# A change to a kernel

A Trainium2 kernel in raw Bass. Each change is traced through the code before it is run; then its result is given, and at the end why.

## The inputs

From the reference program:

~~~python
kernel_name = 'mk_adaln_ffn_d1_seqx_r4_c2a1fe'
_drawn_inputs = setup_inputs
def setup_inputs(seed: int=0):
    np.random.seed(seed)
    _w = jnp.asarray
    def _rec_inputs():
        import jax
        import jax.numpy as jnp
        _rk = jax.random.key(seed)
        x = -0.000125 + 0.9999 * jax.random.normal(jax.random.fold_in(_rk, 1), (8, 256, 1024), jnp.float32)
        _lenS = 256 - jax.random.randint(jax.random.fold_in(_rk, 7), (8,), 0, max(1, 256 // 4) + 1, jnp.int32)
        _lenS2 = 256 - jax.random.randint(jax.random.fold_in(_rk, 8), (8,), 0, max(1, 256 // 4) + 1, jnp.int32)
        itok_B_0_7 = jax.random.randint(jax.random.fold_in(_rk, 11), (8,), 0, 8, jnp.int32)
        return (x, itok_B_0_7)
    x, itok_B_0_7 = _rec_inputs()
    def _L0_cond_setup():
        import jax, jax.numpy as jnp
        import numpy as np
        TOP_K = 2
        LANG_BIAS = 5.0
        SCALING = 32.0 / 16.0
        LANGUAGE_PAD_ID = -1
        key = jax.random.key(seed)
        ks = jax.random.split(key, 6)
        B, T, D, O, E, R = (4, 512, 1024, 1024, 8, 16)
        x = jax.random.normal(ks[0], (B, T, D), dtype=jnp.float32)
        language_ids = jax.random.randint(ks[1], (B,), 0, E).astype(jnp.int64)
        W = jax.random.normal(ks[2], (O, D), dtype=jnp.float32) * (1.0 / np.sqrt(D))
        Wr = jax.random.normal(ks[3], (E, D), dtype=jnp.float32) * (1.0 / np.sqrt(D))
        A = jax.random.normal(ks[4], (E, R, D), dtype=jnp.float32) * (1.0 / np.sqrt(D))
        Bm = jax.random.normal(ks[5], (O, R), dtype=jnp.float32) * 0.0
        Bm = jnp.broadcast_to(Bm, (E, O, R)) + jax.random.normal(ks[5], (E, O, R), dtype=jnp.float32) * 0.02
        return {'x': x, 'language_ids': language_ids, 'W': W, 'Wr': Wr, 'A': A, 'B': Bm}
    _L0_cond_all = _L0_cond_setup()
    _L0_cond_in = {k: v for k, v in _L0_cond_all.items() if k in ('W', 'Wr', 'A', 'B')}
    del _L0_cond_all
    def _L0_ffn_setup():
        import jax, jax.numpy as jnp
        import numpy as np
        HD, M = (1024, 3584)
        key = jax.random.key(seed)
        k_x, k_g, k_u, k_d = jax.random.split(key, 4)
        scale = 1.0 / np.sqrt(HD)
        x = jax.random.normal(k_x, (4, 512, HD), dtype=jnp.float16)
        W_gate = jax.random.normal(k_g, (M, HD), dtype=jnp.float16) * jnp.float16(scale)
        W_up = jax.random.normal(k_u, (M, HD), dtype=jnp.float16) * jnp.float16(scale)
        W_down = jax.random.normal(k_d, (HD, M), dtype=jnp.float16) * jnp.float16(1.0 / np.sqrt(M))
        return {'x': x, 'W_gate': W_gate, 'W_up': W_up, 'W_down': W_down}
    _L0_ffn_all = _L0_ffn_setup()
    _L0_ffn_in = {k: v for k, v in _L0_ffn_all.items() if k in ('W_gate', 'W_up', 'W_down')}
    del _L0_ffn_all
    return {'x': x, 'itok_B_0_7': itok_B_0_7, 'L0_cond_W': _L0_cond_in['W'], 'L0_cond_Wr': _L0_cond_in['Wr'], 'L0_cond_A': _L0_cond_in['A'], 'L0_cond_B': _L0_cond_in['B'], 'L0_ffn_W_gate': _L0_ffn_in['W_gate'], 'L0_ffn_W_up': _L0_ffn_in['W_up'], 'L0_ffn_W_down': _L0_ffn_in['W_down']}
def setup_inputs(seed=0):
    import zlib
    import numpy as np
    out = dict(_drawn_inputs(seed))
    spreads = {}
    factors = {'L0_cond_Wr': 4.671}
    for name, (base, spread) in spreads.items():
        noise = np.random.default_rng([zlib.crc32(name.encode()), seed]).standard_normal(out[name].shape)
        drawn = base * np.exp(spread * noise) if base else spread * noise
        out[name] = jnp.asarray(drawn.astype(out[name].dtype))
    for name, factor in factors.items():
        out[name] = (out[name] * factor).astype(out[name].dtype)
    return out
~~~

## The kernel

This version passes the check below. Parts that the changes do not touch are left out, as marked.

~~~python
from contextlib import ExitStack
import concourse.bass as bass
from concourse import mybir
P = 128
BANK = 512
T = 512
TT = T // P
ALU = mybir.AluOpType
ACT = mybir.ActivationFunctionType
AX = mybir.AxisListType
F32 = mybir.dt.float32
F32R = mybir.dt.float32r
F16 = mybir.dt.float16
# ... lines 14 to 20 left out
EXP_BIAS = 127
Y_TOP = 14
LO_SHIFT = 2.0 ** 11
# ... lines 24 to 30 stand in the diff
HALF = T // 2
XR = 2
OUT = 3
SETS = 4
KB = 1024
def adaln_ffn(nc, xT, ids, W, WrT, AT, BT, Wg, Wu, Wd, outT):
    NB, _, KC, _ = xT.shape
    OC = W.shape[0]
    MC = Wg.shape[0]
    NBATCH = ids.shape[1]
    ER = AT.shape[2]
    E = WrT.shape[2]
    R = ER // E
    TILES = NB * TT
    PER_BATCH = TILES // NBATCH
    RC = ER + E
    K = KC * P
# ... lines 48 to 55 stand in the diff
        def sb(name, kb, shape, dt):
            return nc.alloc_sbuf_tensor_at(name, shape, dt, offset=base_at + int(kb * KB))
        def sem(name):
# ... lines 59 to 64 stand in the diff
        x1_hi = sb("x1_hi", 8, [P, KC, T], F32R)
        x1_raw = sb("x1_raw", 24, [P, KC, T], F32)
        x1_lo = sb("x1_lo", 24, [P, KC, T], F32R)
# ... lines 68 to 70 left out
        wr_raw = sb("wr_raw", 66, [P, KC, E], F32)
        y_raw = sb("y_raw", 66, [P, KC, T], F32)
        sg = sb("sg", 78, [P, SG, T], F32)
# ... lines 74 to 86 stand in the diff
        mix_a = sb("mix_a", 164, [P, 2, 2, KC // 2, P], F16)
        mix_c = sb("mix_c", 168, [P, 2, 3, KC // 2, P], F16)
        m1 = sb("m1", 174, [P, 3, HALF], F32)
# ... lines 90 to 119 left out
        sc = sb("sc", 205.5, [P, NB, 8], F32)
        d_x0 = [sem(f"d_x0_{k}") for k in range(KC)]
        d_x, d_x1 = sem("d_x"), sem("d_x1")
        d_w = [sem(f"d_w{i}") for i in range(W_SLOTS)]
# ... lines 124 to 130 stand in the diff
        d_xr = [sem(f"d_xr{i}") for i in range(XR)]
        d_out = [sem(f"d_out{i}") for i in range(OUT)]
        s_zero, s_ident, s_experts, s_idle = sem("s_zero"), sem("s_ident"), sem("s_experts"), sem("s_idle")
        s_chain = sem("s_chain")
        s_arhi, s_arlo, s_bthi, s_btlo = sem("s_arhi"), sem("s_arlo"), sem("s_bthi"), sem("s_btlo")
        s_xhi, s_xlo, s_whi, s_wlo = sem("s_xhi"), sem("s_xlo"), sem("s_whi"), sem("s_wlo")
        s_w0hi, s_w0lo, s_x1hi, s_x1lo = sem("s_w0hi"), sem("s_w0lo"), sem("s_x1hi"), sem("s_x1lo")
        s_route, s_rl, s_diff, s_exp = sem("s_route"), sem("s_rl"), sem("s_diff"), sem("s_exp")
        s_hg, s_tr, s_hth, s_htl = sem("s_hg"), sem("s_tr"), sem("s_hth"), sem("s_htl")
        s_main, s_y, s_yc = sem("s_main"), sem("s_y"), sem("s_yc")
        s_ymax, s_yall, s_ysc, s_yhi, s_ylo = (sem("s_ymax"), sem("s_yall"), sem("s_ysc"), sem("s_yhi"),
                                               sem("s_ylo"))
        s_wred, s_wown, s_wall, s_wsc = sem("s_wred"), sem("s_wown"), sem("s_wall"), sem("s_wsc")
        s_g, s_u, s_sg, s_hf = sem("s_g"), sem("s_u"), sem("s_sg"), sem("s_hf")
        s_half, s_mix, s_sum = sem("s_half"), sem("s_mix"), sem("s_sum")
        s_m12, s_m34, s_m57, s_m6 = sem("s_m12"), sem("s_m34"), sem("s_m57"), sem("s_m6")
# ... lines 147 to 153 stand in the diff
            return 2 * bank_set(MC * b + m // 2 * 2 + side) + m % 2
        def chunks_of(n):
            return n // MC * MC + n % MC // 2 * 2 + 2
        def nth(n):
# ... lines 158 to 168 stand in the diff
            def load_w(b, o):
                if o >= W_SLOTS:
                    sp.wait_ge(s_main, OC * b + o - W_SLOTS + 1)
                elif b:
                    sp.wait_ge(s_main, OC * b)
                sp.dma_start(w_raw[:, o % W_SLOTS, 1], W[o]).then_inc(d_w[o % W_SLOTS], 16)
            def chunks_done(n):
                sp.wait_ge(s_u if n % 2 else s_g, chunks_of(n))
            def load_gu(b, s):
                n = MC * b + s
                slot = n % GU_SLOTS
# ... lines 180 to 188 left out
                src = (Wg, Wu)[s % 2]
                for row in range(2):
                    sp.dma_start(gu_ring[:, slot, row], src[s // 2 * 2 + row]).then_inc(d_gu[slot], 16)
            def store_mixed(s):
                sp.wait_ge(s_mix, s + 1)
                sp.dma_start(mix_dram[s], mixed[:, s % 2]).then_inc(d_mixed[s % 2], 16)
            def load_mix_a(n):
                if n % MC >= 2:
                    sp.wait_ge(s_m12, nth(n - 2))
                sp.dma_start(mix_a[:, n % 2], mix_dram[n % MC, :, 0:2]).then_inc(d_mix_a[n % 2], 16)
            def load_mix_c(n):
# ... lines 200 to 219 stand in the diff
                        sp.wait_ge(d_out[i], 16 * len(range(i, d, OUT)))
            def load_x0(k):
                sp.dma_start(x_raw[:, k], xT[0, :, k]).then_inc(d_x0[k], 16)
# ... lines 223 to 232 left out
            sp.dma_start(x1_raw[:], xT[1]).then_inc(d_x1, 16)
            for o in range(4, OC):
                load_w(0, o)
            for s in range(1, GU_SLOTS):
                load_gu(0, s)
# ... lines 238 to 249 stand in the diff
                        load_gu(b, s + GU_SLOTS)
                    if b and s + 3 < MC:
# ... lines 252 to 286 stand in the diff
            MM = nc.tensor.matmul
            def warm(count):
                pe.wait_ge(s_idle, 1)
                for _ in range(count):
                    MM(banks[:, 7, :], idle[:, 0:P], idle[:], start=True, stop=True)
            def route_step(k, hi, lo):
                for t in range(TT):
                    MM(banks[:, t, 0:2 * RC], hi[:, k, t * P:(t + 1) * P],
                       ar[:, k].rearrange("p a c -> p (a c)"), start=(k == 0), stop=False,
                       skip_group_check=True)
                    mm = MM(banks[:, t, 0:RC], lo[:, k, t * P:(t + 1) * P], ar[:, k, 0],
# ... lines 298 to 369 left out
                    if o >= 3:
                        lora(b, o)
            def unit_free(n):
                b, s = divmod(n, MC)
                if s >= SETS:
# ... lines 375 to 381 stand in the diff
                b, s = divmod(n, MC)
                bank = banks[:, chunk_bank(b, s // 2 * 2 + row, s % 2), :]
                return bank, gu_ring[:, n % GU_SLOTS, row], (s_u if s % 2 else s_g)
            def first_gateup():
                for n in range(MC):
                    pe.wait_ge(d_gu[n % GU_SLOTS], 32 * (n // GU_SLOTS + 1))
                    if n == 0:
                        for k in range(KC):
                            pe.wait_ge(s_ylo, k + 1)
                            for row in range(2):
                                bank, w, done = chunk(n, row, True)
                                MM(bank, w[:, k, :], y_hi[:, k, :], start=(k == 0), stop=False, skip_group_check=True)
                                mm = MM(bank, w[:, k, :], y_lo[:, k, :], start=False, stop=(k == KC - 1),
                                        skip_group_check=True)
# ... lines 396 to 413 left out
            def products_12(n):
                (even, _, _), (odd, _, _) = chunk(n, 0, False), chunk(n, 1, False)
                if n % MC == 0:
                    pe.wait_ge(s_sum, n // MC)
                pe.wait_ge(d_mix_a[n % 2], 16 * ((n - MC) // 2 + 1))
                unit_free(n)
                block(odd, False, mix_a[:, n % 2, 0], y_sum[:, 0], True)
                block(even, False, mix_a[:, n % 2, 1], y_block(0, 0), True).then_inc(s_m12, 1)
            def products_34(n):
                (even, w_even, _), (odd, w_odd, _) = chunk(n, 0, False), chunk(n, 1, False)
                pe.wait_ge(d_gu[n % GU_SLOTS], 32 * (n // GU_SLOTS + 1))
                pe.wait_ge(s_copy, 2 * nth(n))
                block(odd, True, w_odd[:, 0:KC // 2], y_block(0, 1), False)
                block(even, False, w_even[:, KC // 2:KC], y_block(1, 0), False).then_inc(s_m34, 1)
            def products_576(n):
                (even, _, _), (odd, _, _) = chunk(n, 0, False), chunk(n, 1, False)
                pe.wait_ge(d_mix_c[n % 2], 16 * ((n - MC) // 2 + 1))
                pe.wait_ge(s_34, nth(n))
                block(odd, True, mix_c[:, n % 2, 0], y_block(1, 1), False)
                block(odd, False, mix_c[:, n % 2, 1], y_sum[:, 2], False).then_inc(s_m57, 1)
                block(even, True, mix_c[:, n % 2, 2], y_sum[:, 1], False).then_inc(s_m6, 1)
            def product_high(n, row):
# ... lines 436 to 438 left out
                for k in range(KC):
                    mm = MM(bank, w[:, k, :], y_hi[:, k, :], start=False, stop=(k == KC - 1), skip_group_check=True)
                mm.then_inc(done, 1)
            def gateup(b):
                end = MC * (b + 1)
                for n in range(MC * b, end):
                    if n + 1 < end:
                        products_34(n + 1)
                    product_high(n, 0)
                    if n + 2 < end:
                        products_12(n + 2)
# ... lines 450 to 483 stand in the diff
            route(1)
            for b in range(NB):
                if b:
# ... lines 487 to 495 left out
        def _(dve):
            V = nc.vector
            count = [0]
            def step(ins):
                count[0] += 1
                ins.then_inc(s_chain, 1)
                dve.wait_ge(s_chain, count[0])
# ... lines 503 to 513 left out
            def x_low(k):
                dve.wait_ge(s_xhi, k + 1)
                V.tensor_tensor(x_lo[:, k], x_raw[:, k], x_hi[:, k].bitcast(F32), ALU.subtract).then_inc(s_xlo, 1)
# ... lines 517 to 602 left out
            def y_blocks(b):
# ... lines 604 to 610 left out
                step(V.tensor_tensor(y21, y21, y11, ALU.subtract))
                step(V.tensor_scalar(y_sum[:], y_sum[:], 2.0, None, ALU.mult))
                step(V.tensor_scalar(y11, y11, 2.0, None, ALU.mult))
# ... lines 614 to 620 stand in the diff
                dve.wait_ge(s_wall, 1)
                step(V.tensor_scalar(wmax[:, 1:2], wmax[:, 1:2], WMAX_FLOOR, None, ALU.max))
                bits = wmax[:].bitcast(I32)
# ... lines 624 to 641 left out
            def base(b):
                if b == 1:
                    largest_weight()
                    dve.wait_ge(s_hf, MC)
# ... lines 646 to 648 left out
                    route(b)
                turned_low(b)
# ... lines 651 to 656 stand in the diff
                        x1_low(2 * o - 3)
            def weight_sums(s):
                dve.wait_ge(s_half, s + 1)
                if s >= 2:
                    dve.wait_ge(d_mixed[s % 2], 16 * (s // 2))
                even, odd = halved[:, s % 2, 0], halved[:, s % 2, 1]
                a1, a2, b1, b2 = (w[:, i * KC // 2:(i + 1) * KC // 2] for w in (odd, even) for i in range(2))
                out = mixed[:, s % 2]
                V.tensor_tensor(out[:, 0], a1, b2, ALU.add)
                V.tensor_tensor(out[:, 1], b1, b2, ALU.add)
# ... lines 667 to 672 stand in the diff
                V.scalar_tensor_tensor(out=tile, in0=banks[:, chunk_bank(b, m, 1), :], scalar=sc[:, b, 2:3],
                                       in1=sg[:, n % SG, :], op0=ALU.mult, op1=ALU.mult).then_inc(s_hf, 1)
            def first_gateup():
                for s in range(MC):
# ... lines 677 to 680 left out
                    dve.wait_ge(d_gu[s % GU_SLOTS], 32 * (s // GU_SLOTS + 1))
                    V.tensor_reduce(wmax_part[:, s:s + 1],
# ... lines 683 to 688 stand in the diff
                return even[:, 0:HALF], even[:, HALF:T], odd[:, 0:HALF], odd[:, HALF:T]
            def cross_34(n):
                even_1, _, _, odd_2 = halves(n)
                i = n % 2
                dve.wait_ge(s_m34, nth(n))
                dve.wait_ge(s_copy, 2 * nth(n))
                V.tensor_tensor(m32[:, i], odd_2, m32[:, i], ALU.add).then_inc(s_32, 1)
                dve.wait_ge(s_32, nth(n))
                V.tensor_tensor(m45[:, i], even_1, m32[:, i], ALU.add).then_inc(s_34, 1)
            def cross_45(n):
                _, _, _, odd_2 = halves(n)
                i = n % 2
                dve.wait_ge(s_m57, nth(n))
                dve.wait_ge(s_34, nth(n))
                V.tensor_tensor(m45[:, i], m45[:, i], odd_2, ALU.subtract).then_inc(s_45, 1)
            def complete(n, row):
                _, even_2, odd_1, _ = halves(n)
                b, s = divmod(n, MC)
                dve.wait_ge(s_u if s % 2 else s_g, chunks_of(n) - 1 + row)
                if row == 0:
                    dve.wait_ge(s_1236, nth(n))
                    V.tensor_tensor(even_2, even_2, m1[:, n % 3], ALU.add).then_inc(s_fix, 1)
                else:
                    dve.wait_ge(s_45, nth(n))
                    V.tensor_tensor(odd_1, odd_1, m45[:, n % 2], ALU.add).then_inc(s_fix, 1)
                if s % 2:
# ... lines 715 to 721 stand in the diff
                for n in range(MC * b, end):
                    if n + 1 < end:
                        cross_34(n + 1)
                    complete(n, 0)
                    complete(n, 1)
                    if n + 1 < end:
                        cross_45(n + 1)
# ... lines 729 to 753 stand in the diff
            x_low(1)
            ar_low(1)
            x_low(2)
# ... lines 757 to 765 left out
            for b in range(NB):
                if b:
                    gateup(b)
                else:
# ... lines 770 to 776 stand in the diff
            S = nc.scalar
            for i in range(2):
                ks = slice(i * KC // 2, (i + 1) * KC // 2)
# ... lines 780 to 790 left out
            def x_high(b, k):
                if b == 0:
                    act.wait_ge(d_x0[k], 16)
                else:
                    act.wait_ge(d_x, 16 * b)
                    act.wait_ge(s_main, OC * b)
                S.copy(x_hi[:, k], x_raw[:, k]).then_inc(s_xhi, 1)
            def w_high(b, o):
                i = o % W_SLOTS
                act.wait_ge(d_w[i], 16 * w_loads(b, o))
                S.copy(w_hi[:, i, 0], w_raw[:, i, 1]).then_inc(s_whi, 1)
# ... lines 802 to 856 left out
            def settle(b):
                act.wait_ge(s_ysc, 2 * b + 2)
                if b:
                    act.wait_ge(s_u, MC * b)
                for k in range(KC):
                    S.mul(y_hi[:, k, :], y_raw[:, k, :], sc[:, b, 0:1]).then_inc(s_yhi, 1)
            def silu(b, m):
                n = MC * b + m
                if n >= SG:
                    act.wait_ge(s_hf, n - SG + 1)
                S.activation(sg[:, n % SG, :], banks[:, chunk_bank(b, m, 0), :], ACT.Silu,
                             scale=sc[:, b, 1:2]).then_inc(s_sg, 1)
            def halve(s):
                act.wait_ge(d_gu[s % GU_SLOTS], 32 * (s // GU_SLOTS + 1))
                if s >= 2:
# ... lines 872 to 883 stand in the diff
                    if s % 2 == 0:
# ... lines 885 to 890 stand in the diff
                even, odd = (banks[:, chunk_bank(b, s // 2 * 2 + row, s % 2), 0:HALF] for row in range(2))
                act.wait_ge(s_m12, nth(n))
                if nth(n) > 2:
                    act.wait_ge(s_1236, nth(n) - 2)
                    act.wait_ge(s_34, nth(n) - 2)
                if nth(n) > 3:
                    act.wait_ge(s_fix, 2 * nth(n) - 7)
                S.copy(m1[:, n % 3], odd).then_inc(s_copy, 1)
                S.mul(m32[:, n % 2], even, -1.0).then_inc(s_copy, 1)
            def gateup(b):
                end = MC * (b + 1)
                for n in range(MC * b, end):
# ... lines 903 to 908 left out
                    if s % 2 == 0:
                        act.wait_ge(s_fix, 2 * nth(n))
# ... lines 911 to 922 stand in the diff
            ar_high(1)
            x_high(0, 2)
# ... lines 925 to 936 left out
            for b in range(NB):
                if b:
                    gateup(b)
                else:
# ... lines 941 to 949 stand in the diff
            G.memset(ident[:], 0.0).then_inc(s_zero, 1)
            pool.wait_ge(s_zero, 1)
# ... lines 952 to 955 left out
            def x_low(b, k):
                pool.wait_ge(s_xhi, KC * b + k + 1)
                G.tensor_tensor(x_lo[:, k], x_raw[:, k], x_hi[:, k].bitcast(F32), ALU.subtract).then_inc(s_xlo, 1)
            def w_low(b, o):
                c = OC * b + o
                i = o % W_SLOTS
                pool.wait_ge(s_whi, c)
                G.tensor_tensor(w_lo[:, i, 1], w_raw[:, i, 1], w_hi[:, i, 0].bitcast(F32),
                                ALU.subtract).then_inc(s_wlo, 1)
            def settle(b):
                pool.wait_ge(s_ymax, b + 1)
                G.partition_all_reduce(y_max[:, 1:2], y_max[:, 0:1], P, ABSMAX).then_inc(s_yall, 1)
# ... lines 968 to 974 left out
            def cross_1236(n):
                pool.wait_ge(s_32, nth(n))
                pool.wait_ge(s_copy, 2 * nth(n))
                G.tensor_tensor(m1[:, n % 3], m1[:, n % 3], m32[:, n % 2], ALU.add).then_inc(s_1236, 1)
            for b in range(NB):
                for s in range(MC):
# ... lines 981 to 990 stand in the diff
                if b + 1 < NB:
                    for o in range(W_SLOTS, OC):
                        w_low(b + 1, o)
                    settle(b + 1)
def kernel(x, itok_B_0_7, L0_cond_W, L0_cond_Wr, L0_cond_A, L0_cond_B, L0_ffn_W_gate, L0_ffn_W_up,
# ... lines 996 to 1000 left out
    Wg, Wu, Wd = (np.asarray(a) for a in (L0_ffn_W_gate, L0_ffn_W_up, L0_ffn_W_down))
    D = x.shape[-1]
    NB, KC = x.shape[0] * x.shape[1] // T, D // P
    E, R, _ = A.shape
# ... lines 1005 to 1022 left out
    args.append(nc.dram_tensor("outT", (NB, P, KC, T), F32, kind="ExternalOutput").ap())
# ... lines 1024 to 1027 left out
~~~

## The check

Each version is built for the chip and then run in the instruction-level simulator with its race detector on. The run must end, and the outputs must be finite and agree with the reference within bounds. A version can fail by a data race, a semaphore race, a deadlock, NaN or inf, wrong values, a read of memory that it has not written, or a refusal by the build. The simulator fills memory that was never written with NaN and refuses most reads of bytes that still belong to an earlier tile.

## Change 1, to the kernel above

~~~diff
--- before.py
+++ after.py
@@ -24,7 +24,7 @@
 Y_FLOOR = 2.0 ** -60
 WMAX_FLOOR = 2.0 ** -14
 GU_SLOTS = 4
-DOWN_SLOTS = 2
+PIECE_SLOTS = 7
 W_SLOTS = 3
 WORK = 3
 SG = 4
@@ -48,8 +48,19 @@
     K_LOG = K.bit_length() - 1
     assert K == 1 << K_LOG and ER == P and OC == KC and OC == 8 and NB == 4
     C_LOG = Y_TOP + 1 - 2 * (K_LOG + Y_TOP + 2)
-    SPLIT_X = {8 + k: k for k in range(KC)}
-    SPLIT_W = {18 + 3 * i: i for i in range(W_SLOTS)}
+    MH = MC // 2
+    PIECES = (("raw", 0, 0), ("sum", 1), ("sum", 0), ("raw", 1, 1), ("raw", 1, 0), ("raw", 0, 1),
+              ("sum", 2), ("sum", 3), ("sum", 4))
+    NP = len(PIECES)
+    PAIRS = OC // 2
+    BATCH_PIECES = NP * PAIRS
+    FINAL_C1, FINAL_C0, FINAL_A, FINAL_B, FINAL_5, FINAL_7, FINAL_6 = 2, 3, 5, 6, 7, 8, 9
+    SPLIT_X = [{(17 if b == 0 else 8) + k: k for k in range(KC)} for b in range(NB)]
+    SPLIT_W = [{(9 + 2 * i if b == 0 else 18 + 3 * i): i for i in range(W_SLOTS)} for b in range(NB)]
+    LOAD_X = [15 if b == 0 else 4 for b in range(NB)]
+    LOAD_W = [{(6 if b == 0 else 10) + 2 * i: i for i in range(W_SLOTS)} for b in range(NB)]
+    DOWN_SUMS = {3 * q + 3 + j: [(q, c) for c in cs]
+                 for q in range(PAIRS) for j, cs in enumerate(((0, 1), (2, 3), (4,)))}
     with ExitStack() as ctx:
         base_at = (nc.sbuf_base + 31) // 32 * 32
         ctx.enter_context(nc.sbuf_tensor("arena", [P, (206 * KB + 512) // 4], F32))
@@ -59,6 +70,7 @@
             return ctx.enter_context(nc.semaphore(name))
         banks = ctx.enter_context(nc.psum_tensor("banks", [P, 2 * SETS, BANK], F32))
         mix_dram = nc.dram_tensor("mix_dram", [MC, P, 5, KC // 2, P], F16).ap()
+        down_dram = nc.dram_tensor("down_dram", [PAIRS, 5, P, MH, P], F16).ap()
         h = sb("h", 0, [P, MC, 2, T], F16)
         hf = sb("hf", 6, [P, MC, T], F32)
         work = sb("work", 56, [P, WORK, T], F32)
@@ -74,13 +86,19 @@
         x_hi = sb("x_hi", 86, [P, KC, T], F32R)
         x_raw = sb("x_raw", 102, [P, KC, T], F32)
         x_lo = sb("x_lo", 102, [P, KC, T], F32R)
-        down1 = sb("down1", 86, [P, MC, P], F16)
-        xr = sb("xr", 93, [P, XR, T], F32)
-        o_sb = sb("o_sb", 97, [P, OUT, T], F32)
+        wd_half = sb("wd_half", 86, [P, 2, 2, MC, P], F16)
+        wd_sum = (sb("wd_sum0", 114, [P, MH, P], F16), sb("wd_sum1", 200, [P, MH, P], F16))
+        pieces = [sb(f"piece{i}", 135 + 3.5 * i if i < 2 else 86 + 3.5 * (i - 2), [P, MH, P], F16)
+                  for i in range(PIECE_SLOTS)]
+        xr = sb("xr", 103.5, [P, XR, T], F32)
+        o_sb = sb("o_sb", 107.5, [P, OUT, T], F32)
+        h_sum = sb("h_sum", 113.5, [P, 3, MH, HALF], F16)
+        d1 = sb("d1", 200, [P, HALF], F32)
+        d32 = sb("d32", 201, [P, HALF], F32)
+        d45 = sb("d45", 202, [P, HALF], F32)
         w_hi = sb("w_hi", 118, [P, W_SLOTS, 2, KC, P], F32R)
         w_raw = sb("w_raw", 118, [P, W_SLOTS, 2, KC, P], F32)
         w_lo = sb("w_lo", 118, [P, W_SLOTS, 2, KC, P], F32R)
-        down0 = sb("down0", 134, [P, MC, P], F16)
         y_hi = sb("y_hi", 142, [P, KC, T], F16)
         y_lo = sb("y_lo", 150, [P, KC, T], F16)
         y_sum = sb("y_sum", 158, [P, 3, KC // 2, HALF], F16)
@@ -124,7 +142,9 @@
         d_a = [sem(f"d_a{i}") for i in range(2)]
         d_wr, d_bt, d_ids = sem("d_wr"), sem("d_bt"), sem("d_ids")
         d_gu = [sem(f"d_gu{i}") for i in range(GU_SLOTS)]
-        d_down = [sem(f"d_down{i}") for i in range(DOWN_SLOTS)]
+        d_piece = [sem(f"d_piece{i}") for i in range(PIECE_SLOTS)]
+        d_wd = [sem(f"d_wd{i}") for i in range(2)]
+        d_dsum = [sem(f"d_dsum{i}") for i in range(2)]
         d_mixed = [sem(f"d_mixed{i}") for i in range(2)]
         d_mix_a = [sem(f"d_mix_a{i}") for i in range(2)]
         d_mix_c = [sem(f"d_mix_c{i}") for i in range(2)]
@@ -147,7 +167,8 @@
         s_copy, s_32, s_34, s_45, s_1236, s_fix = (sem("s_copy"), sem("s_32"), sem("s_34"), sem("s_45"),
                                                    sem("s_1236"), sem("s_fix"))
         s_rs, s_hhi, s_hlo = sem("s_rs"), sem("s_hhi"), sem("s_hlo")
-        s_dl, s_dh, s_ol, s_o = sem("s_dl"), sem("s_dh"), sem("s_ol"), sem("s_o")
+        s_dhalf, s_dsum, s_hsum, s_piece = sem("s_dhalf"), sem("s_dsum"), sem("s_hsum"), sem("s_piece")
+        s_dcopy, s_d32, s_d34, s_oh, s_o = sem("s_dcopy"), sem("s_d32"), sem("s_d34"), sem("s_oh"), sem("s_o")
         def bank_set(n):
             return (n + 2) % SETS if n < MC else n % SETS
         def chunk_bank(b, m, side):
@@ -158,11 +179,15 @@
             return n - MC + 1
         def w_loads(b, o):
             return len(range(o % W_SLOTS, OC, W_SLOTS)) * b + o // W_SLOTS + 1
-        down_ring = (down0, down1)
+        def piece_loads(b, j):
+            return len(range(j % PIECE_SLOTS, BATCH_PIECES, PIECE_SLOTS)) * b + j // PIECE_SLOTS + 1
+        def pieces_done(b, q, final):
+            return BATCH_PIECES * b + NP * q + final
         def base_bank(o):
             return 4 + o % 4
-        def down_bank(d, part):
-            return 4 + 2 * (d % 2) + part
+        def down_banks(q):
+            i = 4 * (q % 2)
+            return (banks[:, i, :], banks[:, i + 1, :]), (banks[:, i + 2, :], banks[:, i + 3, :])
         block = ctx.enter_context(nc.Block())
         @block.sync
         def _(sp):
@@ -200,20 +225,37 @@
                 if n % MC >= 2:
                     sp.wait_ge(s_m6, nth(n - 2))
                 sp.dma_start(mix_c[:, n % 2], mix_dram[n % MC, :, 2:5]).then_inc(d_mix_c[n % 2], 16)
-            def load_down(b, o):
-                d = OC * b + o
-                if o >= DOWN_SLOTS:
-                    sp.wait_ge(s_dh, d - DOWN_SLOTS + 1)
+            def load_piece(b, j):
+                if j >= PIECE_SLOTS:
+                    sp.wait_ge(s_piece, pieces_done(b, 0, j - PIECE_SLOTS + 1))
                 elif b + 1 < NB:
-                    sp.wait_ge(s_main, OC * (b + 1) + (OC if o else 6))
-                sp.dma_start(down_ring[d % DOWN_SLOTS][:], Wd[o]).then_inc(d_down[d % DOWN_SLOTS], 16)
+                    sp.wait_ge(s_main, OC * (b + 1) + (6 if j < 2 else OC))
+                q, kind = j // NP, PIECES[j % NP]
+                if kind[0] == "raw":
+                    src = Wd[2 * q + kind[1], :, kind[2] * MH:(kind[2] + 1) * MH]
+                else:
+                    src = down_dram[q, kind[1]]
+                sp.dma_start(pieces[j % PIECE_SLOTS][:], src).then_inc(d_piece[j % PIECE_SLOTS], 16)
             def load_xr(d):
                 if d % OC >= XR:
-                    sp.wait_ge(s_ol, d - XR + 1)
-                sp.dma_start(xr[:, d % XR], xT[d // OC, :, d % OC]).then_inc(d_xr[d % XR], 16)
+                    sp.wait_ge(s_oh, d - XR + 1)
+                sp.dma_start(xr[:, d % XR], xT[d // OC, :, d % OC ^ 1]).then_inc(d_xr[d % XR], 16)
             def store(d):
                 sp.wait_ge(s_o, d + 1)
-                sp.dma_start(outT[d // OC, :, d % OC], o_sb[:, d % OUT]).then_inc(d_out[d % OUT], 16)
+                sp.dma_start(outT[d // OC, :, d % OC ^ 1], o_sb[:, d % OUT]).then_inc(d_out[d % OUT], 16)
+            def load_wd(q):
+                if q < 2:
+                    sp.wait_ge(s_main, OC)
+                else:
+                    sp.wait_ge(s_dsum, 5 * (q - 1))
+                for row in range(2):
+                    sp.dma_start(wd_half[:, q % 2, row], Wd[2 * q + row]).then_inc(d_wd[q % 2], 16)
+            def store_down_sum(i):
+                sp.wait_ge(s_dsum, i + 1)
+                sp.dma_start(down_dram[i // 5, i % 5], wd_sum[i % 2][:]).then_inc(d_dsum[i % 2], 16)
+            def down_sums_stored():
+                for i in range(2):
+                    sp.wait_ge(d_dsum[i], 16 * 5 * PAIRS // 2)
             def stored(d):
                 for i in range(OUT):
                     if len(range(i, d, OUT)):
@@ -238,12 +280,20 @@
             for b in range(NB):
                 for s in range(MC):
                     if b + 1 < NB:
-                        if s == 4:
-                            sp.wait_ge(s_main, OC * (b + 1))
-                            stored(OC * b)
+                        if s == LOAD_X[b]:
+                            if b == 0:
+                                sp.wait_ge(s_main, OC)
+                                sp.wait_ge(s_dsum, 5 * PAIRS)
+                                down_sums_stored()
+                            else:
+                                sp.wait_ge(s_piece, BATCH_PIECES * b)
+                                stored(OC * b)
                             sp.dma_start(x_raw[:], xT[b + 1]).then_inc(d_x, 16)
-                        if s in (10, 12, 14):
-                            load_w(b + 1, (s - 10) // 2)
+                        if s in LOAD_W[b]:
+                            load_w(b + 1, LOAD_W[b][s])
+                    if b == 0 and s == 0:
+                        load_wd(0)
+                        load_wd(1)
                     if b and s + 4 < MC:
                         load_mix_a(MC * b + s + 4)
                     if s + GU_SLOTS < MC:
@@ -252,35 +302,43 @@
                         load_mix_c(MC * b + s + 3)
                     if b == 0:
                         store_mixed(s)
+                        for q, c in DOWN_SUMS.get(s, ()):
+                            store_down_sum(5 * q + c)
+                            if c == 4 and q + 2 < PAIRS:
+                                load_wd(q + 2)
                 if b + 1 < NB:
                     for o in range(W_SLOTS, OC):
                         load_w(b + 1, o)
-                load_down(b, 0)
-                load_down(b, 1)
-                load_xr(OC * b)
-                load_xr(OC * b + 1)
-                if b + 1 < NB:
-                    load_gu(b + 1, 0)
-                    sp.wait_ge(s_y, OC * (b + 2))
-                    if b == 0:
-                        for i in range(2):
-                            sp.wait_ge(d_mixed[i], 16 * MC // 2)
-                    for n in range(MC * (b + 1), MC * (b + 1) + 2):
-                        load_mix_a(n)
-                        load_mix_c(n)
-                for o in range(OC):
-                    d = OC * b + o
-                    if o + 2 < OC:
-                        load_down(b, o + 2)
-                    store(d)
-                    if o + 2 < OC:
-                        load_xr(d + 2)
-                    if o < GU_SLOTS - 1 and b + 1 < NB:
-                        load_gu(b + 1, o + 1)
+                for j in range(BATCH_PIECES):
+                    load_piece(b, j)
+                    if j == PIECE_SLOTS - 1:
+                        load_xr(OC * b)
+                        load_xr(OC * b + 1)
+                        if b + 1 < NB:
+                            load_gu(b + 1, 0)
+                    q, i = divmod(j - PIECE_SLOTS, NP)
+                    if q >= 1 and i == 0:
+                        store(OC * b + 2 * q - 2)
+                        store(OC * b + 2 * q - 1)
+                    if 0 <= q < PAIRS - 1 and i == 6:
+                        load_xr(OC * b + 2 * q + 2)
+                        load_xr(OC * b + 2 * q + 3)
+                    if q == 1 and i == 1 and b + 1 < NB:
+                        for s in range(1, GU_SLOTS):
+                            load_gu(b + 1, s)
+                        sp.wait_ge(s_y, OC * (b + 2))
+                        if b == 0:
+                            for k in range(2):
+                                sp.wait_ge(d_mixed[k], 16 * MC // 2)
+                        for n in range(MC * (b + 1), MC * (b + 1) + 2):
+                            load_mix_a(n)
+                            load_mix_c(n)
                 if b + 1 < NB:
                     load_mix_a(MC * (b + 1) + 2)
                     load_mix_a(MC * (b + 1) + 3)
                     load_mix_c(MC * (b + 1) + 2)
+                store(OC * b + OC - 2)
+                store(OC * b + OC - 1)
             stored(OC * NB)
         @block.tensor
         def _(pe):
@@ -375,7 +433,7 @@
                     pe.wait_ge(s_hf if s % 2 else s_sg, chunks_of(n - SETS))
                 elif s >= 2:
                     if b:
-                        pe.wait_ge(s_o, OC * b - 3 + s)
+                        pe.wait_ge(s_o, OC * b)
                     else:
                         pe.wait_ge(s_hg, 2)
             def chunk(n, row, high):
@@ -450,34 +508,71 @@
                     product_high(n, 1)
                     if n + 1 < end:
                         products_576(n + 1)
+            def piece(b, j):
+                pe.wait_ge(d_piece[j % PIECE_SLOTS], 16 * piece_loads(b, j))
+                return pieces[j % PIECE_SLOTS]
+            def down_high(bank, w, half, start):
+                for k in range(MH):
+                    mm = MM(bank, w[:, k, :], h[:, half * MH + k, 0, :], start=(start and k == 0), stop=False,
+                            skip_group_check=True)
+                return mm
+            def down_low(bank, second, w, y, start):
+                at = slice(HALF, T) if second else slice(0, HALF)
+                for k in range(MH):
+                    mm = MM(bank[:, at], w[:, k, :], y[:, k, :], start=(start and k == 0), stop=False,
+                            skip_group_check=True)
+                return mm
             def down(b):
-                for o in range(OC):
-                    d = OC * b + o
-                    slot = d % DOWN_SLOTS
-                    pe.wait_ge(d_down[slot], 16 * (d // DOWN_SLOTS + 1))
-                    for part, done, evac in ((1, s_dl, s_ol), (0, s_dh, s_o)):
-                        bank = banks[:, down_bank(d, 1 - part), :]
-                        if o >= 2:
-                            pe.wait_ge(evac, d - 1)
-                        elif b + 1 < NB:
-                            pe.wait_ge(s_yc, OC * (b + 1) + 4 + 2 * o + (1 - part) + 1)
-                        else:
-                            pe.wait_ge(s_hf if o else s_sg, MC * (b + 1))
-                        for m in range(MC):
-                            if o == 0 and part == 1:
-                                pe.wait_ge(s_hlo, MC * b + m + 1)
-                            mm = MM(bank, down_ring[slot][:, m, :], h[:, m, part, :], start=(m == 0),
-                                    stop=(m == MC - 1))
-                        mm.then_inc(done, 1)
-                    if b + 1 < NB:
-                        n = MC * (b + 1)
-                        if o == 5:
-                            products_12(n)
-                        if o == 6:
-                            products_34(n)
-                            products_12(n + 1)
-                        if o == 7:
-                            products_576(n)
+                h11, h12 = (h[:, 0:MH, 1, j * HALF:(j + 1) * HALF] for j in range(2))
+                h21, h22 = (h[:, MH:MC, 1, j * HALF:(j + 1) * HALF] for j in range(2))
+                for q in range(PAIRS):
+                    n = MC * (b + 1)
+                    ahead = q == PAIRS - 1 and b + 1 < NB
+                    i, j = PAIRS * b + q, NP * q
+                    (even, odd), (even_hi, odd_hi) = down_banks(q)
+                    if q >= 2:
+                        pe.wait_ge(s_o, OC * b + 2 * q - 2)
+                    elif b + 1 == NB:
+                        pe.wait_ge(s_sg, MC * NB - (2 if q == 0 else 0))
+                        pe.wait_ge(s_hf, MC * NB - (2 if q == 0 else 0))
+                    elif q == 1:
+                        pe.wait_ge(s_yc, OC * (b + 2))
+                    w = piece(b, j)
+                    if q == 0:
+                        for k in range(MH):
+                            pe.wait_ge(s_hhi, MC * b + k + 1)
+                            mm = MM(even_hi, w[:, k, :], h[:, k, 0, :], start=(k == 0), stop=False,
+                                    skip_group_check=True)
+                        mm.then_inc(s_piece, 1)
+                        pe.wait_ge(s_hlo, MC * b + MH)
+                    else:
+                        down_high(even_hi, w, 0, True).then_inc(s_piece, 1)
+                    down_low(even, False, piece(b, j + 1), h11, True).then_inc(s_piece, 1)
+                    pe.wait_ge(s_hsum, 5 * b + 1)
+                    down_low(odd, False, piece(b, j + 2), h_sum[:, 0], True).then_inc(s_piece, 1)
+                    if ahead:
+                        products_12(n)
+                    pe.wait_ge(s_hhi, MC * (b + 1))
+                    down_high(odd_hi, piece(b, j + 3), 1, True).then_inc(s_piece, 1)
+                    w = piece(b, j + 4)
+                    down_high(odd_hi, w, 0, False)
+                    if ahead:
+                        products_34(n)
+                        products_12(n + 1)
+                    pe.wait_ge(s_dcopy, 2 * i + 2)
+                    pe.wait_ge(s_hsum, 5 * b + 3)
+                    down_low(odd, True, w, h12, False).then_inc(s_piece, 1)
+                    w = piece(b, j + 5)
+                    down_high(even_hi, w, 1, False)
+                    pe.wait_ge(s_hsum, 5 * b + 5)
+                    down_low(even, False, w, h21, False).then_inc(s_piece, 1)
+                    if ahead:
+                        products_576(n)
+                    pe.wait_ge(s_d32, i + 1)
+                    down_low(odd, True, piece(b, j + 6), h22, False).then_inc(s_piece, 1)
+                    down_low(odd, False, piece(b, j + 7), h_sum[:, 2], False).then_inc(s_piece, 1)
+                    pe.wait_ge(s_d34, i + 1)
+                    down_low(even, True, piece(b, j + 8), h_sum[:, 1], False).then_inc(s_piece, 1)
             warm(14)
             arrive()
             base(0)
@@ -614,7 +709,7 @@
                 V.tensor_scalar(y22, y22, 2.0, None, ALU.mult).then_inc(s_sum, 1)
             def out_scales(b):
                 step(V.tensor_scalar(sc[:, b, 3:4], sc[:, b, 1:2], sc[:, b, 1:2], wmax[:, 3:4], ALU.mult, ALU.mult))
-                step(V.tensor_scalar(sc[:, b, 4:5], sc[:, b, 3:4], 1.0 / LO_SHIFT, None, ALU.mult))
+                step(V.tensor_scalar(sc[:, b, 4:5], sc[:, b, 3:4], 2.0 / LO_SHIFT, None, ALU.mult))
             def largest_weight():
                 dve.wait_ge(s_wred, MC)
                 V.tensor_reduce(wmax[:, 0:1], wmax_part[:], AX.X, ALU.max).then_inc(s_wown, 1)
@@ -651,6 +746,8 @@
                 for o in range(OC):
                     if b == 1:
                         late_split(10 + 18 * o // OC, 10 + 18 * (o + 1) // OC)
+                    if b and o == OC - 1:
+                        h_sums(b - 1)
                     chunk_max(b, o)
                     if b == 0 and 2 <= o < 6:
                         x1_low(2 * o - 4)
@@ -667,6 +764,15 @@
                 V.tensor_tensor(out[:, 2], a1, a2, ALU.add)
                 V.tensor_tensor(out[:, 3], a2, b2, ALU.subtract)
                 V.tensor_tensor(out[:, 4], b1, a1, ALU.subtract).then_inc(s_mix, 1)
+            def down_weight_sum(q, c):
+                n = 5 * q + c
+                dve.wait_ge(s_dhalf, 4 * q + (2, 3, 4, 4, 4)[c])
+                if n >= 2:
+                    dve.wait_ge(d_dsum[n % 2], 16 * (n // 2))
+                b1, b2, a1, a2 = (wd_half[:, q % 2, row, i * MH:(i + 1) * MH] for row in range(2) for i in range(2))
+                left, right, op = ((a1, b2, ALU.add), (b1, b2, ALU.add), (a1, a2, ALU.add), (a2, b2, ALU.subtract),
+                                   (b1, a1, ALU.subtract))[c]
+                V.tensor_tensor(wd_sum[n % 2][:], left, right, op).then_inc(s_dsum, 1)
             def product(b, m, tile):
                 n = MC * b + m
                 dve.wait_ge(s_sg, n + 1)
@@ -683,6 +789,8 @@
                                     gu_ring[:, s % GU_SLOTS].rearrange("p s k j -> p (s k j)"), AX.X, ALU.max,
                                     apply_absolute_value=True).then_inc(s_wred, 1)
                     weight_sums(s)
+                    for q, c in DOWN_SUMS.get(s, ()):
+                        down_weight_sum(q, c)
             def halves(n):
                 b, s = divmod(n, MC)
                 even, odd = (banks[:, chunk_bank(b, s // 2 * 2 + row, s % 2), :] for row in range(2))
@@ -715,7 +823,7 @@
                     dve.wait_ge(s_fix, 2 * nth(n) - 1 + row)
                     m = s // 2 * 2 + row
                     if m == 0:
-                        dve.wait_ge(s_dh, OC * b)
+                        dve.wait_ge(s_piece, BATCH_PIECES * b)
                     product(b, m, work[:, (MC * b + m) % WORK, :])
             def gateup(b):
                 end = MC * (b + 1)
@@ -729,25 +837,60 @@
                     if n % 2:
                         for c in range(n - 1, n + 1):
                             low(c, work[:, c % WORK, :])
+            def h_sums(b):
+                h11, h12 = (h[:, 0:MH, 1, j * HALF:(j + 1) * HALF] for j in range(2))
+                h21, h22 = (h[:, MH:MC, 1, j * HALF:(j + 1) * HALF] for j in range(2))
+                dve.wait_ge(s_hlo, MC * (b + 1))
+                if b + 1 < NB:
+                    dve.wait_ge(s_main, OC * (b + 2))
+                V.tensor_tensor(h_sum[:, 0], h11, h22, ALU.add).then_inc(s_hsum, 1)
+                V.tensor_tensor(h_sum[:, 1], h11, h12, ALU.add).then_inc(s_hsum, 1)
+                dve.wait_ge(s_hsum, 5 * b + 2)
+                step(V.tensor_tensor(h12, h12, h22, ALU.subtract))
+                V.tensor_scalar(h12, h12, 0.5, None, ALU.mult).then_inc(s_hsum, 1)
+                V.tensor_tensor(h_sum[:, 2], h21, h22, ALU.add).then_inc(s_hsum, 1)
+                dve.wait_ge(s_hsum, 5 * b + 4)
+                step(V.tensor_tensor(h21, h21, h11, ALU.subtract))
+                V.tensor_scalar(h21, h21, 0.5, None, ALU.mult).then_inc(s_hsum, 1)
             def down(b):
-                for o in range(OC):
-                    d = OC * b + o
-                    tile = o_sb[:, d % OUT, :]
-                    dve.wait_ge(s_dl, d + 1)
-                    dve.wait_ge(d_xr[d % XR], 16 * (d // XR + 1))
-                    if d >= OUT:
-                        dve.wait_ge(d_out[d % OUT], 16 * (d // OUT))
-                    V.scalar_tensor_tensor(out=tile, in0=banks[:, down_bank(d, 0), :], scalar=sc[:, b, 4:5],
-                                           in1=xr[:, d % XR, :], op0=ALU.mult, op1=ALU.add).then_inc(s_ol, 1)
-                    dve.wait_ge(s_dh, d + 1)
-                    dve.wait_ge(s_ol, d + 1)
-                    V.scalar_tensor_tensor(out=tile, in0=banks[:, down_bank(d, 1), :], scalar=sc[:, b, 3:4],
-                                           in1=tile, op0=ALU.mult, op1=ALU.add).then_inc(s_o, 1)
-                    if b + 1 < NB:
-                        if o == 6:
-                            cross_34(MC * (b + 1))
-                        if o == 7:
-                            cross_45(MC * (b + 1))
+                for q in range(PAIRS):
+                    i = PAIRS * b + q
+                    (even, odd), (even_hi, odd_hi) = down_banks(q)
+                    first, second = OC * b + 2 * q, OC * b + 2 * q + 1
+                    tile_odd, tile_even = (o_sb[:, d % OUT, :] for d in (first, second))
+                    if q == PAIRS - 1 and b + 1 < NB:
+                        cross_34(MC * (b + 1))
+                    dve.wait_ge(s_piece, pieces_done(b, q, FINAL_A))
+                    dve.wait_ge(s_dcopy, 2 * i + 2)
+                    V.tensor_tensor(d32[:], odd[:, HALF:T], d32[:], ALU.add).then_inc(s_d32, 1)
+                    for d, tile, bank, final in ((first, tile_odd, odd_hi, FINAL_A), (second, tile_even, even_hi, FINAL_B)):
+                        dve.wait_ge(s_piece, pieces_done(b, q, final))
+                        if d == second:
+                            dve.wait_ge(s_d32, i + 1)
+                            V.tensor_tensor(d45[:], even[:, 0:HALF], d32[:], ALU.add).then_inc(s_d34, 1)
+                        dve.wait_ge(d_xr[d % XR], 16 * (d // XR + 1))
+                        if d >= OUT:
+                            dve.wait_ge(d_out[d % OUT], 16 * (d // OUT))
+                        V.scalar_tensor_tensor(out=tile, in0=bank, scalar=sc[:, b, 3:4], in1=xr[:, d % XR, :],
+                                               op0=ALU.mult, op1=ALU.add).then_inc(s_oh, 1)
+                    step(V.tensor_tensor(d1[:], d1[:], d32[:], ALU.add))
+                    dve.wait_ge(s_oh, second + 1)
+                    step(V.scalar_tensor_tensor(out=tile_even[:, HALF:T], in0=d1[:], scalar=sc[:, b, 4:5],
+                                                in1=tile_even[:, HALF:T], op0=ALU.mult, op1=ALU.add))
+                    dve.wait_ge(s_piece, pieces_done(b, q, FINAL_7))
+                    dve.wait_ge(s_d34, i + 1)
+                    step(V.tensor_tensor(d45[:], d45[:], odd[:, HALF:T], ALU.subtract))
+                    step(V.scalar_tensor_tensor(out=tile_odd[:, 0:HALF], in0=d45[:], scalar=sc[:, b, 4:5],
+                                                in1=tile_odd[:, 0:HALF], op0=ALU.mult, op1=ALU.add))
+                    V.scalar_tensor_tensor(out=tile_odd, in0=odd, scalar=sc[:, b, 4:5], in1=tile_odd,
+                                           op0=ALU.mult, op1=ALU.add).then_inc(s_o, 1)
+                    if q == PAIRS - 1 and b + 1 < NB:
+                        cross_45(MC * (b + 1))
+                    dve.wait_ge(s_piece, pieces_done(b, q, FINAL_6))
+                    V.scalar_tensor_tensor(out=tile_even, in0=even, scalar=sc[:, b, 4:5], in1=tile_even,
+                                           op0=ALU.mult, op1=ALU.add).then_inc(s_o, 1)
+                    if q == 0 and b + 1 < NB:
+                        settle(b + 1)
             V.memset(idle[:], 0.0).then_inc(s_idle, 1)
             ar_low(0)
             x_low(0)
@@ -770,7 +913,8 @@
                     first_gateup()
                 if b + 1 < NB:
                     base(b + 1)
-                    settle(b + 1)
+                else:
+                    h_sums(b)
                 down(b)
         @block.scalar
         def _(act):
@@ -872,12 +1016,17 @@
                     act.wait_ge(s_mix, s - 1)
                 S.mul(halved[:, s % 2].rearrange("p r k j -> p (r k j)"),
                       gu_ring[:, s % GU_SLOTS].rearrange("p r k j -> p (r k j)"), 0.5).then_inc(s_half, 1)
+            def halve_down(q, i):
+                act.wait_ge(d_wd[q % 2], 32 * (q // 2 + 1))
+                row, half = ((1, 0), (0, 1), (0, 0), (1, 1))[i]
+                tile = wd_half[:, q % 2, row, half * MH:(half + 1) * MH]
+                S.mul(tile, tile, 0.5).then_inc(s_dhalf, 1)
             def next_parts(b, s):
                 if b + 1 < NB:
-                    if s in SPLIT_X:
-                        x_high(b + 1, SPLIT_X[s])
-                    if s in SPLIT_W:
-                        w_high(b + 1, SPLIT_W[s])
+                    if s in SPLIT_X[b]:
+                        x_high(b + 1, SPLIT_X[b][s])
+                    if s in SPLIT_W[b]:
+                        w_high(b + 1, SPLIT_W[b][s])
             def first_gateup():
                 for s in range(MC):
                     halve(s)
@@ -885,6 +1034,10 @@
                         for m in (s, s + 1):
                             act.wait_ge(s_g, m + 1)
                             silu(0, m)
+                    q, j = divmod(s - 1, 3)
+                    if 0 <= q < PAIRS:
+                        for i in ((0,), (1, 2), (3,))[j]:
+                            halve_down(q, i)
                     next_parts(0, s)
             def copy_12(n):
                 b, s = divmod(n, MC)
@@ -911,12 +1064,20 @@
                         silu(b, s + 1)
                     else:
                         if s == 1:
-                            act.wait_ge(s_dl, OC * b)
-                            act.wait_ge(s_dh, OC * b)
+                            act.wait_ge(s_piece, BATCH_PIECES * b)
                         for c in (n - 1, n):
                             act.wait_ge(s_hf, c + 1)
                             high(c, work[:, c % WORK, :])
                     next_parts(b, s)
+            def copy_down(b, q):
+                i = PAIRS * b + q
+                (even, odd), _ = down_banks(q)
+                act.wait_ge(s_piece, pieces_done(b, q, FINAL_C1))
+                if i:
+                    act.wait_ge(s_o, OC * b + 2 * q)
+                S.mul(d32[:], even[:, 0:HALF], -1.0).then_inc(s_dcopy, 1)
+                act.wait_ge(s_piece, pieces_done(b, q, FINAL_C0))
+                S.copy(d1[:], odd[:, 0:HALF]).then_inc(s_dcopy, 1)
             ar_high(0)
             x_high(0, 0)
             x_high(0, 1)
@@ -941,9 +1102,14 @@
                     first_gateup()
                 if b + 1 < NB:
                     base(b + 1)
-                    settle(b + 1)
-                    copy_12(MC * (b + 1))
-                    copy_12(MC * (b + 1) + 1)
+                for q in range(PAIRS):
+                    copy_down(b, q)
+                    if b + 1 < NB:
+                        if q == 0:
+                            settle(b + 1)
+                        if q == PAIRS - 1:
+                            copy_12(MC * (b + 1))
+                            copy_12(MC * (b + 1) + 1)
         @block.gpsimd
         def _(pool):
             G = nc.gpsimd
@@ -981,10 +1147,10 @@
                     if b:
                         cross_1236(MC * b + s)
                     if b + 1 < NB:
-                        if s - 1 in SPLIT_X:
-                            x_low(b + 1, SPLIT_X[s - 1])
-                        if s - 1 in SPLIT_W:
-                            w_low(b + 1, SPLIT_W[s - 1])
+                        if s - 1 in SPLIT_X[b]:
+                            x_low(b + 1, SPLIT_X[b][s - 1])
+                        if s - 1 in SPLIT_W[b]:
+                            w_low(b + 1, SPLIT_W[b][s - 1])
                 if b == 0:
                     pool.wait_ge(s_wown, 1)
                     G.partition_all_reduce(wmax[:, 1:2], wmax[:, 0:1], P, ABSMAX).then_inc(s_wall, 1)
~~~

### Trace

**1. The hunks in order.**
- Constants: `DOWN_SLOTS` becomes `PIECE_SLOTS = 7`. There are new tables `PIECES`, `DOWN_SUMS` and `LOAD_*`, and `SPLIT_*` become per-batch.
- Memory: `down_dram`, `wd_half`, `wd_sum`, `pieces`, moved `xr` and `o_sb`, `h_sum`, `d1`, `d32`, `d45`.
- Semaphores: `d_piece`, `d_wd`, `d_dsum`, `s_dhalf`, `s_dsum`, `s_hsum`, `s_piece`, `s_dcopy`, `s_d32`, `s_d34`, `s_oh`.
- `down_banks(q)`: banks 0-3 for even q, 4-7 for odd q.
- SP: `load_piece`, `load_wd`, `store_down_sum`, and a new load order.
- PE: `unit_free` wait and `down`.
- DVE: `out_scales` factor, `h_sums` in `base`, `down_weight_sum`, `down`, `settle` moved.
- ACT: `halve_down`, `copy_down`, moved `settle` and `copy_12`.
- Pool: per-batch `SPLIT_*`.

**2. Bytes.** With MC = 28 and MH = 14, a piece is 14·128·2 = 3584 B = 3.5 KiB.
- `wd_half` covers 86-114 and `wd_sum0` 114-117.5.
- Pieces 2-6 cover 86-103.5, `xr` 103.5-107.5, `o_sb` 107.5-113.5.
- `h_sum` is 3·14·256·2 = 21 KiB, so 113.5-134.5. Pieces 0 and 1 cover 135-142.
- `d1`, `d32` and `d45` lie in 200-203, inside `wd_sum1`.

The buffers live together do not overlap.

**3. Do the new loads overwrite live x or w data?** Pieces 0 and 1 cover w slot 2, last used by o = 5, and `load_piece` waits for `OC * (b + 1) + 6`. The others wait for all eight mains. `h_sums(b - 1)` waits `s_main >= OC * (b + 1)` in batch terms. `load_wd(0)` waits `s_main, OC`. The x load at s = 15 waits `s_dsum` 20 and both `d_dsum` at 160, which is ten stores each. For b >= 1 it waits `s_piece, BATCH_PIECES * b` and the stores. Closed.

**4. Weight sums.** `halve_down` goes a1, b2, b1, a2. The thresholds (2,3,4,4,4) match a1+b2, b1+b2, a1+a2 and the rest. `DOWN_SUMS` runs s = 3 to 14, before s = 15. `load_wd(2)` waits `s_dsum` 5 and is issued at s = 5, while ACT needs it at s = 7. Every one of the 20 DRAM blocks is written before the first piece load. Closed.

**5. The algebra.** Take odd row a and even row b. The pieces give:
- j+1: M2/2; j+2: M1/2
- j+4: a1·(h12−h22)/2 = M3/2; j+5: M4/2
- j+6: M5/2; j+7: M7/2; j+8: M6/2

Then `d32` = (M3−M2)/2, and `d45` = even first half + d32 = (M3+M4)/2. Subtracting odd second half (M3+M5)/2 leaves (M4−M5)/2. `d1` = (M1+M3−M2)/2. The four quarters come out right, and `2.0 / LO_SHIFT` undoes the half. Row indices use `d % OC ^ 1`, so the first output of a pair is the odd row, as loaded. Values close.

**6. PSUM bits.** M2 and M1 start their banks. The Trainium skill, on PSUM, says such a start clears the whole bank's bits, so later M6 and M3 at the other columns overwrite with `start=False`. Later products to the same columns add. Closed.

**7. Bank sharing inside a pair.** ACT reads even and odd before PE passes `s_dcopy, 2 * i + 2`. DVE reads odd before `s_d32`, and even before `s_d34`. High banks are read after FINAL_A = 5 and FINAL_B = 6, when their last writes are complete. Closed.

**8. `h_sums` order.** Increments: `h_sum[0]` 1, `h_sum[1]` 2, h12 3, `h_sum[2]` 4, h21 5. The in-place writes follow waits for 2 and 4. PE waits 1, 3 and 5. Closed.

**9. Does the ring stall?** Slot 0 gets six loads per batch and the others five, as `piece_loads` counts. Load j waits for `s_piece` 36b+j−6. Stores stand after j = 16, 25 and 34. Output 3 needs store 0, output 5 needs store 2, output 7 needs store 4, and each stands before any piece load that waits, through `s_piece`, for that output. In pair 3, `products_34(n)` waits `s_copy`, which follows `copy_down(b, 3)` with its inputs already finished. `products_576(n)` waits `s_34` from `cross_34`, placed before DVE's FINAL_A wait. No cycle shows.

**10. Bank reuse between pairs.** For q = 2, PE waits `s_o >= 8b+2`, so pair 0 is evacuated. For q = 3 it waits `8b+4`, so pair 1 is evacuated from banks 4-7. Last batch: `s_sg` and `s_hf` at 110 cover m <= 109, which are banks 0-3, and 112 covers 4-7. Closed.

**11. The next batch's first products.** At q = 3 with b+1 < NB, PE runs `products_12(n)` directly after piece j+2. For n = 28, `bank_set(28)` = 0, so even is bank 0 and odd is bank 1. `down_banks(2)` also gives even = bank 0 and odd = bank 1. Does anything order these writes after DVE's reads of pair 2?

DVE's last reads of pair 2 are `in0=odd` (after FINAL_7) and `in0=even` (after FINAL_6). Their completion is `s_o` = 8b+5 and 8b+6.

**12. Every wait PE passes before that write, b = 0.**
- Start of q = 3: `pe.wait_ge(s_o, OC * b + 2 * q - 2)` gives 4. That is pair 1 only.
- `s_hsum` 1: old.
- `d_piece` for 27, 28, 29: SP issues load 29 after the stores at j = 25, which wait for `s_o` 4. The stores waiting for 5 and 6 stand after load 34.
- `s_sum, 1`: raised in DVE `settle(1)`, after pair 0.
- `d_mix_a[0]` 16: issued after j = 17, which is older still.
- `unit_free(28)`: s = 0, so neither `s >= SETS` nor `elif s >= 2` applies.

None of these reaches 6.

**13. Could `s_dcopy` supply the order?** `copy_down(b, 3)` does wait for `s_o` 8b+6, and PE waits its `s_dcopy`. That wait stands after `products_12(n)`, `products_34(n)` and `products_12(n + 1)`. `products_34(n)` waits `s_copy`, raised by ACT after `copy_down(b, 3)`, so it and `products_12(29)` on banks 2 and 3 are covered. Only `products_12(28)` on banks 0 and 1 is bare. The body of `block` is left out, but its call passes only operands and flags. The same hole exists at n = 56 and 84.

**14. How real is it?** PE has about three pieces of work between the end of pair 2 and this write, so DVE may usually be finished by then. Time is not an order, though. A DVE held on an output slot's DMA could still be reading when PE writes the same bank. The Trainium skill's PSUM page asks for semaphore guards by bank × quadrant.

**15. Remaining places.** `unit_free` for s = 2 and 3 waits `s_o, OC * b`, which covers pair 3's banks 4-7. `d32` and `d1` are rewritten only after `s_o` 8b+2q. The h overwrite waits for `s_piece`. The clearing of route banks 0-3 before q = 0 rests on lines left out.

**16. Weighing.** Algebra, space and progress all close. The one open access is `products_12(MC * (b + 1))` writing banks 0 and 1, with no wait that implies pair 2's final DVE reads. The forecast is an unordered PSUM access reported by the race detector. The remaining doubt is whether the detector judges by ordering or by actual overlap in time.

Verdict before the run: it fails with a data race (chance of passing: 23 in 100).

### Result

The version failed with a data race.

~~~text
PsumBankConflict: PSUM bank conflict (core 0): PE WRITE(banks) and the earlier DVE READ(banks) both use PSUM bank 1, partitions 0-31, and nothing orders them: the earlier instruction is DVE instruction #445 and engine PE is only synchronized with DVE instructions through #439.
Prior Instruction I-11598 : DVE TensorScalarPtr wait:S[s_chain]>=99 out=[dt.float32@o_sb_75_set+512:[[1536, 128], [1, 512]]] in=[dt.float32@banks_set+512:[[4096, 128], [1, 512]], dt.float32@sc_119_set+4:[[32, 128], [1, 1]], dt.float32@o_sb_75_set+512:[[1536, 128], [1, 512]]] op0=AluOpType.mult reverse0=False op1=AluOpType.add reverse1=False apply_transpose=False is_tensor_scalar_addr=False is_scalar_tensor_tensor=True is_tensor_tensor_scan=False negate_second_output=False  update:S[s_o]++1
Current Instruction I-3625 :  PE Matmult wait:S[d_mix_a0]>=16 out=[dt.float32@banks_set+512:[[4096, 128], [1, 256]]] in=[dt.float16@y_sum_85_set:[[3072, 128], [1, 256]], dt.float16@mix_a_86_set:[[2048, 128], [1, 128]]] start_tensor_calc=True stop_tensor_calc=False tile_size=(128, 128) tile_position=(0, 0) 
~~~

## Trying a fix

Steps 11, 12 and 16 found this fault: DVE instruction #445, updating `s_o`, is pair 2's `in0=odd` read of bank 1; PE, synchronized only through #439, starts `products_12(28)` there. PE needs `s_o` at 8b + 6, which also covers bank 0's later read.

~~~diff
--- before.py
+++ after.py
@@ -552,4 +552,5 @@
                     down_low(odd, False, piece(b, j + 2), h_sum[:, 0], True).then_inc(s_piece, 1)
                     if ahead:
+                        pe.wait_ge(s_o, OC * b + 2 * q)
                         products_12(n)
                     pe.wait_ge(s_hhi, MC * (b + 1))
~~~

The wait makes both evacuations of pair 2 precede the writes to banks 0 and 1, for n = 28, 56 and 84. It should not deadlock: pair 2's pieces are already issued, its `xr` loads and the store that output 5 needs stand before load 29, and increments 7 and 8 come only after later pieces. The remaining risk is a second fault, for instance in batches that the failed run never reached or in left-out lines. Chance of passing: 77 in 100.

The patched version passed the check.

The run confirms that the added wait orders both of pair 2's last reads before the early products, and that no second fault shows in this check; the patched version was not run on a chip. The patch cures the fault and keeps the whole change. The product in bank 1 now also waits for the later read of bank 0, which it does not need. `unit_free`, which has no wait for s below 2, is another place for it.

## Why change 1 failed

The deciding rule, from the message, is that a PE write and an earlier DVE read on the same bank and partitions need an order.

In the kernel before the change, `down_bank` used only banks 4-7, so the down evacuations never read banks 0 and 1, which `products_12(28)` writes.

The result could also go wrong on a chip. The Trainium skill's PSUM page says a TensorE write and a VectorE read on one bank and quadrant at the same time raise `PSUM_COLLISION`, and the read can return wrong data. A late read would also find new products. No chip run shows whether the two overlap in time.

The trace in hindsight. The forecast was right, and steps 11 and 12 decided it. Step 12 claims to list every wait that PE passes, but it leaves out `s_d34` at 3, which PE passes in pair 2 and which reaches further in DVE's order than `s_o` 4. Counting back six DVE instructions from #445 gives the write of `d45` that raises it, #439. That write still stands before both last reads, so the step's conclusion holds. The result settles the doubt in step 16, since the message judges by "nothing orders them". It also bears out step 11 where the body of `block` is left out: the reported matmul writes bank 1. Step 2 rested partly on unprinted buffers, step 12 on the unprinted body of `settle`, and step 15 on unprinted route lines. The trace named no second fault, and the patched version showed none in the check.

To carry over. When a rewrite moves a phase onto more PSUM banks, list each product of the next phase issued early into them. Check that some wait before its first write covers, directly or through another engine, the last evacuation read of the same bank and quadrant.
